# A change to a kernel

A Trainium2 kernel in raw Bass. Each change is traced through the code before it is run; then its result is given, and at the end why.

## The reference

~~~python
import numpy as np
import jax
import jax.numpy as jnp
def _softmax(x, axis=-1):
    return jax.nn.softmax(x, axis=axis)
def _gelu(x):
    return jax.nn.gelu(x, approximate=True)
def _silu(x):
    return jax.nn.silu(x)
def _sigmoid(x):
    return jax.nn.sigmoid(x)
def _layernorm(x, axis=-1, eps=1e-05):
    m = jnp.mean(x, axis=axis, keepdims=True)
    v = jnp.var(x, axis=axis, keepdims=True)
    return (x - m) / jnp.sqrt(v + eps)
def _scatter_add(tgt, idx, src, axis=0):
    return tgt.at[idx].add(src)
def _segment_sum(src, seg, n):
    return jax.ops.segment_sum(src, seg, n)
kernel_name = 'mk_adj_preln_d1_adj_r2_e38114'
def setup_inputs(seed: int=0):
    np.random.seed(seed)
    _w = jnp.asarray
    def _rec_inputs():
        import jax
        import jax.numpy as jnp
        _gk = jax.random.key(seed)
        x = -0.000929 + 1 * jax.random.normal(jax.random.fold_in(_gk, 1), (8192, 128), jnp.float32)
        _w = (1.0 + jnp.arange(8192, dtype=jnp.float32)) ** (-0.5)
        _w = _w / _w.mean()
        _pij = jnp.clip(0.00195312 * _w[:, None] * _w[None, :], 0.0, 1.0)
        _a = jax.random.uniform(jax.random.fold_in(_gk, 2), (8192, 8192)) < _pij
        _a = jnp.logical_or(_a, jnp.eye(8192, dtype=bool))
        _af = _a.astype(jnp.float32)
        _af = _af * jax.random.uniform(jax.random.fold_in(_gk, 3), (8192, 8192), jnp.float32, 0.05, 1)
        adj = _af
        return (x, adj)
    x, adj = _rec_inputs()
    def _L0_gnn_setup():
        import jax, jax.numpy as jnp
        import numpy as np
        N, E, D = (4096, 4096, 128)
        key = jax.random.key(seed)
        k1, k2 = jax.random.split(key)
        X = jax.random.normal(k1, (N, D), dtype=jnp.float32)
        H = jax.random.uniform(k2, (N, E), dtype=jnp.float32)
        return {'X': X, 'H': H}
    _L0_gnn_all = _L0_gnn_setup()
    _L0_gnn_in = {k: v for k, v in _L0_gnn_all.items() if k in ()}
    del _L0_gnn_all
    return {'x': x, 'adj': adj}
def reference(x, adj):
    import jax
    import jax.numpy as jnp
    def _L0_gnn_ref(X, H):
        import jax, jax.numpy as jnp
        import numpy as np
        N, E, D = (4096, 4096, 128)
        msg = jnp.matmul(H.T, X)
        inv_deg = 1.0 / H.sum(axis=0)
        inv_deg = jnp.where(jnp.isinf(inv_deg), 0.0, inv_deg)
        return msg * inv_deg[:, None]
    h = jnp.maximum(_layernorm(x, axis=-1), 0.0)
    x = x + _L0_gnn_ref(h, adj)
    return x
_drawn_inputs = setup_inputs
def setup_inputs(seed=0):
    import zlib
    import numpy as np
    out = dict(_drawn_inputs(seed))
    spreads = {}
    factors = {}
    for name, (base, spread) in spreads.items():
        noise = np.random.default_rng([zlib.crc32(name.encode()), seed]).standard_normal(out[name].shape)
        drawn = base * np.exp(spread * noise) if base else spread * noise
        out[name] = jnp.asarray(drawn.astype(out[name].dtype))
    for name, factor in factors.items():
        out[name] = (out[name] * factor).astype(out[name].dtype)
    return out
~~~

## The kernel

This version passes the check below.

~~~python
from contextlib import ExitStack
import numpy as np
import concourse.bass as bass
from concourse import mybir
ALU = mybir.AluOpType
ACT = mybir.ActivationFunctionType
F32 = mybir.dt.float32
F32R = mybir.dt.float32r
P = 128
EPS = 1e-5
FLT_MAX = float(np.finfo(np.float32).max)
BANKS = 8
BANK = 512
RAW = 6
RING = 3
SPLIT_BANK0 = 0
WHOLE_BANK0 = 3
DEGREE_BANK0 = 5
TURN_BANK = 7
def build_gnn_kernel(nc: bass.Bass, x: bass.AP, adj: bass.AP, out: bass.AP):
    N, D = x.shape
    TILES = N // P
    GROUP_COLS = 2048
    GROUPS = N // GROUP_COLS
    BLOCKS = GROUP_COLS // P
    SPLIT = (10, 12, 12, 12)
    WHOLE = tuple(BLOCKS - s for s in SPLIT)
    SUM_W = D + 1
    WHOLE_BANKS = 2
    PER_BANK = tuple(w // WHOLE_BANKS for w in WHOLE)
    PER_ROUND = BANK // P
    ROUNDS = 3
    POOL_BLOCKS = 4
    POOL_COLS = POOL_BLOCKS * P
    MAX_COLS = max(SPLIT) * P
    HEAD = TILES % RAW
    ITERS = TILES // RAW
    assert D == P and RAW == 6 and RING == 3 and HEAD == 4
    assert all(-(-s // PER_ROUND) == ROUNDS for s in SPLIT) and SPLIT_BANK0 + ROUNDS == WHOLE_BANK0
    assert all(n * WHOLE_BANKS == w and n * SUM_W <= BANK for n, w in zip(PER_BANK, WHOLE))
    assert MAX_COLS - POOL_COLS == 2 * BANK and WHOLE_BANK0 + WHOLE_BANKS == DEGREE_BANK0
    def split_cols(g):
        return SPLIT[g] * P
    def round_blocks(g, r):
        return range(r * PER_ROUND, min((r + 1) * PER_ROUND, SPLIT[g]))
    def round_cols(g, r):
        return r * BANK, min(BANK, split_cols(g) - r * BANK)
    x_parts = [0, HEAD, HEAD + RAW, HEAD + 3 * RAW, HEAD + 5 * RAW, HEAD + 7 * RAW, TILES]
    stretches = [(1, 3), (3, 5), (5, ITERS - 2)]
    x_stretches = [(2, 4), (4, ITERS)]
    adj_tiles = adj.rearrange("(t p) e -> p t e", p=P)
    x_tiles = x.rearrange("(t p) d -> p t d", p=P)
    out_tiles = out.rearrange("(t p) d -> p t d", p=P)
    with ExitStack() as ctx:
        def sb(name, shape, dt=F32):
            return ctx.enter_context(nc.sbuf_tensor(name, shape, dt))
        def sem(name):
            return ctx.enter_context(nc.semaphore(name))
        adj_raw = sb("adj_raw", [P, RAW, GROUP_COLS])
        adj_hi = sb("adj_hi", [P, RING, MAX_COLS], F32R)
        adj_lo = sb("adj_lo", [P, RING, MAX_COLS], F32R)
        x_sb = sb("x_sb", [P, TILES, D])
        h_all = sb("h_all", [P, TILES, 2 * SUM_W])
        h_parts = h_all[:, :, :].rearrange("p t (a w) -> p t a w", w=SUM_W)
        h_rounded = sb("h_rounded", [P, RAW, D], F32R)
        h_fixed = sb("h_fixed", [P, RING, 2, D], F32R)
        deg_pool = sb("deg_pool", [P, 2, POOL_COLS])
        deg_dve = sb("deg_dve", [P, MAX_COLS - POOL_COLS])
        split_sums = sb("split_sums", [P, MAX_COLS])
        whole_sums = sb("whole_sums", [P, WHOLE_BANKS, max(PER_BANK) * SUM_W])
        identity = sb("identity", [P, P])
        one = sb("one", [P, 1])
        stats = sb("stats", [P, RAW, 6])
        moments = sb("moments", [P, RAW, 2])
        var_eps = sb("var_eps", [P, RAW])
        minus_half = sb("minus_half", [P, RAW])
        rstd = sb("rstd", [P, RAW])
        shift = sb("shift", [P, RAW])
        inv_deg = sb("inv_deg", [P, BLOCKS])
        inv_clamped = sb("inv_clamped", [P, BLOCKS])
        inv_finite = sb("inv_finite", [P, BLOCKS])
        inv_used = sb("inv_used", [P, BLOCKS])
        sums = ctx.enter_context(nc.psum_tensor("sums", [P, BANKS, BANK], F32))
        adj_landed = [sem(f"adj_landed{k}") for k in range(RAW)]
        x_landed = [sem(f"x_landed{n}") for n in range(len(x_parts) - 1)]
        hi_ready = sem("hi_ready")
        lo_ready = sem("lo_ready")
        deg_added = sem("deg_added")
        pool_added = sem("pool_added")
        multiplied = sem("multiplied")
        whole_final = sem("whole_final")
        degrees_final = sem("degrees_final")
        degrees_read = sem("degrees_read")
        split_final = sem("split_final")
        whole_copied = sem("whole_copied")
        split_copied = sem("split_copied")
        turned = sem("turned")
        round_finished = sem("round_finished")
        whole_finished = sem("whole_finished")
        constants_set = sem("constants_set")
        ones_set = sem("ones_set")
        head_step = sem("head_step")
        head_var_ready = sem("head_var_ready")
        stats_ready = sem("stats_ready")
        moments_ready = sem("moments_ready")
        var_ready = sem("var_ready")
        rstd_ready = sem("rstd_ready")
        shift_ready = sem("shift_ready")
        relu_ready = sem("relu_ready")
        rounded_ready = sem("rounded_ready")
        h_ready = sem("h_ready")
        inv_step = sem("inv_step")
        stored = sem("stored")
        block = ctx.enter_context(nc.Block())
        def tile_of(i, k):
            return k if i is None else HEAD + RAW * i + k
        def unit(g, i, k):
            return g * TILES + tile_of(i, k)
        def slot(g, i, k, slots):
            return (g * TILES + (k if i is None else HEAD + k)) % slots
        def uses(g, i, k):
            if i is None:
                return (g * TILES + k) // RAW + 1
            return (g * TILES + HEAD + k) // RAW + i + 1
        def wait_back(eng, semaphore, g, i, k, back):
            if g > 0 or not (i is None or isinstance(i, int)) or tile_of(i, k) >= back:
                eng.wait_ge(semaphore, unit(g, i, k) - back + 1)
        def chunk_tiles(i):
            return (0, HEAD) if i is None else (HEAD + RAW * i, RAW)
        def wait_chunk(eng, semaphore, i):
            eng.wait_ge(semaphore, 1 if i is None else i + 2)
        def wait_scale(eng, semaphore, i):
            eng.wait_ge(semaphore, i + 1)
        def whole_bank_sums(g):
            return sums[:, WHOLE_BANK0:WHOLE_BANK0 + WHOLE_BANKS, 0:PER_BANK[g] * SUM_W]
        def degree_columns(g):
            return sums[:, TURN_BANK, 0:SPLIT[g]]
        def degree_sums(g):
            flat = sums[:, DEGREE_BANK0:DEGREE_BANK0 + 2, :].rearrange("p b c -> p (b c)")
            return flat[:, 0:split_cols(g) - POOL_COLS]
        def turn_bank(g, r):
            return TURN_BANK if g < GROUPS - 1 else (DEGREE_BANK0, DEGREE_BANK0 + 1, SPLIT_BANK0)[r]
        @block.sync
        def _(sp):
            def load_adj(g, i, k):
                s = slot(g, i, k, RAW)
                sp.dma_start(adj_raw[:, s, :],
                             adj_tiles[:, tile_of(i, k), g * GROUP_COLS:(g + 1) * GROUP_COLS]
                             ).then_inc(adj_landed[s], 16)
            def reload(g, i, k0, k1):
                for k in range(k0, k1):
                    wait_back(sp, multiplied, g, i, k, RAW)
                    wait_back(sp, deg_added, g, i, k, RAW)
                    wait_back(sp, pool_added, g, i, k, RAW)
                    load_adj(g, i, k)
            def load_x(n):
                rows = slice(x_parts[n], x_parts[n + 1])
                sp.dma_start(x_sb[:, rows, :], x_tiles[:, rows, :]).then_inc(x_landed[n], 16)
            load_x(0)
            reload(0, None, 0, 1)
            load_x(1)
            reload(0, None, 1, 3)
            load_x(2)
            reload(0, None, 3, HEAD)
            reload(0, 0, 0, RAW // 2)
            load_x(3)
            reload(0, 0, RAW // 2, RAW)
            reload(0, 1, 0, RAW)
            for n, (i0, i1) in enumerate(x_stretches):
                load_x(4 + n)
                with sp.Fori(i0, i1) as i:
                    reload(0, i, 0, RAW)
            for g in range(1, GROUPS):
                reload(g, None, 0, HEAD)
                with sp.Fori(0, 4) as i:
                    reload(g, i, 0, RAW)
                sp.wait_ge(whole_finished, g)
                sp.wait_ge(round_finished, ROUNDS * g)
                sp.dma_start(out_tiles[:, (g - 1) * BLOCKS:g * BLOCKS, :],
                             x_sb[:, (g - 1) * BLOCKS:g * BLOCKS, :]).then_inc(stored, 16)
                with sp.Fori(4, ITERS) as i:
                    reload(g, i, 0, RAW)
            t0 = (GROUPS - 1) * BLOCKS
            sp.wait_ge(whole_finished, GROUPS)
            t1 = t0 + SPLIT[GROUPS - 1]
            sp.dma_start(out_tiles[:, t1:, :], x_sb[:, t1:, :]).then_inc(stored, 16)
            for r in range(ROUNDS):
                sp.wait_ge(round_finished, ROUNDS * (GROUPS - 1) + r + 1)
                blocks = round_blocks(GROUPS - 1, r)
                rows = slice(t0 + blocks.start, t0 + blocks.stop)
                sp.dma_start(out_tiles[:, rows, :], x_sb[:, rows, :]).then_inc(stored, 16)
            sp.wait_ge(stored, 16 * (GROUPS + ROUNDS))
        @block.gpsimd
        def _(pool):
            def add_degrees(g, i, k):
                part = deg_pool[:, g % 2, :]
                adj_cols = adj_raw[:, slot(g, i, k, RAW), 0:POOL_COLS]
                pool.wait_ge(adj_landed[slot(g, i, k, RAW)], 16 * uses(g, i, k))
                if i is None and k == 0:
                    if g >= 2:
                        pool.wait_ge(degrees_final, g - 1)
                    nc.gpsimd.tensor_copy(part, adj_cols).then_inc(pool_added, 1)
                else:
                    wait_back(pool, pool_added, g, i, k, 1)
                    nc.gpsimd.tensor_tensor(part, part, adj_cols, ALU.add).then_inc(pool_added, 1)
            def chunk_rstd(i):
                wait_scale(pool, var_ready, i)
                wait_scale(pool, relu_ready, i)
                nc.gpsimd.tensor_tensor(rstd[:, :], var_eps[:, :], minus_half[:, :],
                                        ALU.pow).then_inc(rstd_ready, 1)
            nc.gpsimd.memset(identity[:, :], 0.0).then_inc(constants_set, 1)
            nc.gpsimd.memset(minus_half[:, :], -0.5).then_inc(constants_set, 1)
            nc.gpsimd.memset(one[:, :], 1.0).then_inc(ones_set, 1)
            pool.wait_ge(constants_set, 2)
            nc.gpsimd.affine_select(out=identity[:, :], in_=identity[:, :], compare_op=ALU.not_equal,
                                    fill=1.0, base=0, pattern=[[-1, P]],
                                    channel_multiplier=1).then_inc(ones_set, 1)
            pool.wait_ge(head_var_ready, 1)
            nc.gpsimd.tensor_tensor(rstd[:, 0:HEAD], var_eps[:, 0:HEAD], minus_half[:, 0:HEAD],
                                    ALU.pow).then_inc(head_step, 1)
            for k in range(HEAD):
                add_degrees(0, None, k)
                if k == 2:
                    chunk_rstd(0)
            with pool.Fori(0, ITERS - 1) as i:
                for k in range(RAW):
                    add_degrees(0, i, k)
                    if k == 0:
                        chunk_rstd(i + 1)
            for k in range(RAW):
                add_degrees(0, ITERS - 1, k)
            for g in range(1, GROUPS):
                for k in range(HEAD):
                    add_degrees(g, None, k)
                with pool.Fori(0, ITERS) as i:
                    for k in range(RAW):
                        add_degrees(g, i, k)
        @block.scalar
        def _(act):
            def normalise(i):
                t0, n = chunk_tiles(i)
                for k in range(n):
                    last = nc.scalar.activation(h_all[:, t0 + k, 0:D], x_sb[:, t0 + k, :], ACT.Relu,
                                                bias=shift[:, k:k + 1], scale=rstd[:, k:k + 1])
                last.then_inc(relu_ready, 1)
            def round_h(i):
                t0, n = chunk_tiles(i)
                nc.scalar.activation(h_rounded[:, 0:n, :], h_all[:, bass.ds(t0, n), 0:D],
                                     ACT.Copy).then_inc(rounded_ready, 1)
            def round_adj(g, i, k):
                s = slot(g, i, k, RING)
                act.wait_ge(adj_landed[slot(g, i, k, RAW)], 16 * uses(g, i, k))
                wait_back(act, multiplied, g, i, k, RING)
                nc.scalar.activation(adj_hi[:, s, 0:split_cols(g)],
                                     adj_raw[:, slot(g, i, k, RAW), 0:split_cols(g)],
                                     ACT.Copy).then_inc(hi_ready, 1)
            def fix_h(g, i, k):
                nc.scalar.activation(h_fixed[:, slot(g, i, k, RING), :, :],
                                     h_parts[:, tile_of(i, k), :, 0:D],
                                     ACT.Copy).then_inc(hi_ready, 1)
            def round_and_fix(g, i, k):
                round_adj(g, i, k)
                fix_h(g, i, k)
            def copy_whole(g):
                act.wait_ge(whole_final, g + 1)
                if g > 0:
                    act.wait_ge(whole_finished, g)
                nc.scalar.activation(whole_sums[:, :, 0:PER_BANK[g] * SUM_W], whole_bank_sums(g),
                                     ACT.Copy).then_inc(whole_copied, 1)
            def copy_split(g):
                if g > 0:
                    act.wait_ge(turned, ROUNDS * g)
                for r in range(ROUNDS):
                    if r < ROUNDS - 1:
                        act.wait_ge(split_final, (ROUNDS - 1) * g + r + 1)
                    else:
                        act.wait_ge(multiplied, (g + 1) * TILES)
                    c, w = round_cols(g, r)
                    nc.scalar.activation(split_sums[:, c:c + w], sums[:, SPLIT_BANK0 + r, 0:w],
                                         ACT.Copy).then_inc(split_copied, 1)
            def iteration(g, i, next_h=False):
                for k in range(RAW):
                    if next_h and k == 2:
                        wait_scale(act, shift_ready, i + 1)
                    if next_h and k == 3:
                        wait_chunk(act, relu_ready, i + 1)
                    if g == 0 and k == 0:
                        wait_chunk(act, h_ready, i)
                    round_and_fix(g, i, k)
                    if next_h and k == 2:
                        normalise(i + 1)
                    if next_h and k == 3:
                        round_h(i + 1)
            round_adj(0, None, 0)
            act.wait_ge(relu_ready, 1)
            round_h(None)
            wait_chunk(act, h_ready, None)
            fix_h(0, None, 0)
            for k in range(1, HEAD):
                round_and_fix(0, None, k)
            act.wait_ge(shift_ready, 1)
            normalise(0)
            act.wait_ge(relu_ready, 2)
            round_h(0)
            with act.Fori(0, ITERS - 1) as i:
                iteration(0, i, True)
            iteration(0, ITERS - 1)
            for g in range(1, GROUPS):
                for k in range(HEAD):
                    if k == 2:
                        copy_whole(g - 1)
                        copy_split(g - 1)
                    round_and_fix(g, None, k)
                with act.Fori(0, ITERS) as i:
                    iteration(g, i)
            copy_split(GROUPS - 1)
        @block.vector
        def _(dve):
            def head_relu():
                dve.wait_ge(x_landed[0], 16)
                for k in range(HEAD):
                    nc.vector.bn_stats(stats[:, k, :], x_sb[:, k, :]).then_inc(head_step, 1)
                for k in range(HEAD):
                    dve.wait_ge(head_step, k + 1)
                    nc.vector.bn_aggr(moments[:, k, :], stats[:, k, :]).then_inc(head_step, 1)
                dve.wait_ge(head_step, 2 * HEAD)
                nc.vector.tensor_scalar(var_eps[:, 0:HEAD], moments[:, 0:HEAD, 1], EPS, None,
                                        ALU.add).then_inc(head_var_ready, 1)
                for k in range(HEAD):
                    nc.vector.tensor_scalar(h_all[:, k, 0:D], x_sb[:, k, :], moments[:, k, 0:1],
                                            None, ALU.subtract).then_inc(head_step, 1)
                dve.wait_ge(head_step, 3 * HEAD + 1)
                for k in range(HEAD):
                    last = nc.vector.tensor_scalar(h_all[:, k, 0:D], h_all[:, k, 0:D],
                                                   rstd[:, k:k + 1], 0.0, ALU.mult, ALU.max)
                last.then_inc(relu_ready, 1)
            def chunk_stats(i):
                t0, n = chunk_tiles(i)
                for k in range(n):
                    last = nc.vector.bn_stats(stats[:, k, :], x_sb[:, t0 + k, :])
                last.then_inc(stats_ready, 1)
            def chunk_moments():
                for k in range(RAW):
                    last = nc.vector.bn_aggr(moments[:, k, :], stats[:, k, :])
                last.then_inc(moments_ready, 1)
            def variance(i):
                wait_scale(dve, moments_ready, i)
                nc.vector.tensor_scalar(var_eps[:, :], moments[:, :, 1], EPS, None,
                                        ALU.add).then_inc(var_ready, 1)
            def offset(i):
                wait_scale(dve, rstd_ready, i)
                nc.vector.scalar_tensor_tensor(out=shift[:, :], in0=moments[:, :, 0], scalar=-1.0,
                                               in1=rstd[:, :], op0=ALU.mult,
                                               op1=ALU.mult).then_inc(shift_ready, 1)
            def chunk_h_lo(i):
                t0, n = chunk_tiles(i)
                wait_chunk(dve, rounded_ready, i)
                nc.vector.tensor_tensor(h_all[:, bass.ds(t0, n), SUM_W:SUM_W + D],
                                        h_all[:, bass.ds(t0, n), 0:D],
                                        h_rounded[:, 0:n, :].bitcast(F32), ALU.subtract).then_inc(h_ready, 1)
            def split_adj(g, i, k):
                s, raw = slot(g, i, k, RING), slot(g, i, k, RAW)
                dve.wait_ge(hi_ready, 2 * unit(g, i, k) + 1)
                wait_back(dve, multiplied, g, i, k, RING)
                cols = split_cols(g)
                nc.vector.tensor_tensor(adj_lo[:, s, 0:cols], adj_raw[:, raw, 0:cols],
                                        adj_hi[:, s, 0:cols].bitcast(F32),
                                        ALU.subtract).then_inc(lo_ready, 1)
            def add_degrees(g, i, k):
                part = degree_sums(g)
                adj_cols = adj_raw[:, slot(g, i, k, RAW), POOL_COLS:split_cols(g)]
                wait_back(dve, deg_added, g, i, k, 1)
                if i is None and k == 0:
                    nc.vector.tensor_copy(part, adj_cols).then_inc(deg_added, 1)
                elif isinstance(i, int) and i == ITERS - 1 and k == RAW - 1:
                    if g > 0:
                        dve.wait_ge(degrees_final, g)
                    nc.vector.tensor_tensor(deg_dve[:, 0:split_cols(g) - POOL_COLS], adj_cols, part,
                                            ALU.add).then_inc(deg_added, 1)
                else:
                    nc.vector.tensor_tensor(part, adj_cols, part, ALU.add).then_inc(deg_added, 1)
            steps = [0]
            def step(instruction):
                steps[0] += 1
                instruction.then_inc(inv_step, 1)
                dve.wait_ge(inv_step, steps[0])
            def inverse(reciprocals, b0, banks, per_bank):
                def used(values):
                    return values[:, b0:b0 + banks * per_bank].rearrange("p (b j) -> p b j", j=per_bank)
                reciprocals(used(inv_deg))
                step(nc.vector.tensor_scalar(used(inv_clamped), used(inv_deg), FLT_MAX, -FLT_MAX,
                                             ALU.min, ALU.max))
                step(nc.vector.tensor_tensor(used(inv_finite), used(inv_deg), used(inv_clamped),
                                             ALU.is_equal))
                step(nc.vector.tensor_tensor(used(inv_used), used(inv_clamped), used(inv_finite),
                                             ALU.mult))
            def finish_block(g, b, total):
                rows = g * BLOCKS + b
                return nc.vector.scalar_tensor_tensor(
                    out=x_sb[:, rows, :], in0=total, scalar=inv_used[:, b:b + 1], in1=x_sb[:, rows, :],
                    op0=ALU.mult, op1=ALU.add)
            def finish_whole(g, bank_sums):
                whole = bank_sums.rearrange("p b (j w) -> p b j w", w=SUM_W)
                def reciprocals(to):
                    step(nc.vector.reciprocal(to, whole[:, :, :, D]))
                inverse(reciprocals, SPLIT[g], WHOLE_BANKS, PER_BANK[g])
                for j in range(WHOLE[g]):
                    last = finish_block(g, SPLIT[g] + j, whole[:, j // PER_BANK[g], j % PER_BANK[g], 0:D])
                last.then_inc(whole_finished, 1)
            def inverse_split(g):
                def reciprocals(to):
                    dve.wait_ge(degrees_final, g + 1)
                    nc.vector.reciprocal(to, degree_columns(g).rearrange("p (b j) -> p b j", b=1)
                                         ).then_inc(degrees_read, 1)
                    dve.wait_ge(degrees_read, g + 1)
                inverse(reciprocals, 0, 1, SPLIT[g])
            def finish_round(g, r):
                dve.wait_ge(turned, ROUNDS * g + r + 1)
                for j, b in enumerate(round_blocks(g, r)):
                    last = finish_block(g, b, sums[:, turn_bank(g, r), j * P:(j + 1) * P])
                last.then_inc(round_finished, 1)
            def finish_during(g, t):
                if t == 2:
                    dve.wait_ge(whole_copied, g + 1)
                    finish_whole(g, whole_sums[:, :, 0:PER_BANK[g] * SUM_W])
                if t == 5:
                    inverse_split(g)
                if t in (9, 13, 17):
                    finish_round(g, (t - 9) // 4)
            def iteration(g, i, next_h=False, later_h=False, finish=False):
                for k in range(RAW):
                    split_adj(g, i, k)
                    if next_h and k == 0:
                        variance(i + 1)
                    if next_h and k == 1:
                        offset(i + 1)
                    if later_h and k == 4:
                        chunk_stats(i + 2)
                    if later_h and k == 5:
                        wait_scale(dve, stats_ready, i + 2)
                    add_degrees(g, i, k)
                    if next_h and k == 3:
                        chunk_h_lo(i + 1)
                    if later_h and k == 5:
                        chunk_moments()
                    if finish:
                        finish_during(g - 1, HEAD + RAW * i + k)
            nc.vector.memset(h_all[:, :, D:D + 1], 1.0).then_inc(ones_set, 1)
            head_relu()
            chunk_h_lo(None)
            split_adj(0, None, 0)
            add_degrees(0, None, 0)
            dve.wait_ge(x_landed[1], 16)
            chunk_stats(0)
            split_adj(0, None, 1)
            dve.wait_ge(stats_ready, 1)
            chunk_moments()
            add_degrees(0, None, 1)
            variance(0)
            split_adj(0, None, 2)
            add_degrees(0, None, 2)
            dve.wait_ge(x_landed[2], 16)
            chunk_stats(1)
            offset(0)
            split_adj(0, None, 3)
            dve.wait_ge(shift_ready, 1)
            dve.wait_ge(stats_ready, 2)
            chunk_moments()
            add_degrees(0, None, 3)
            chunk_h_lo(0)
            iteration(0, 0, True, True)
            for n, (i0, i1) in enumerate(stretches):
                dve.wait_ge(x_landed[3 + n], 16)
                with dve.Fori(i0, i1) as i:
                    iteration(0, i, True, True)
            iteration(0, ITERS - 2, True)
            iteration(0, ITERS - 1)
            for g in range(1, GROUPS):
                for k in range(HEAD):
                    split_adj(g, None, k)
                    add_degrees(g, None, k)
                    finish_during(g - 1, k)
                for i in range(3):
                    iteration(g, i, finish=True)
                with dve.Fori(3, ITERS - 1) as i:
                    iteration(g, i)
                iteration(g, ITERS - 1)
            g = GROUPS - 1
            dve.wait_ge(whole_final, GROUPS)
            finish_whole(g, whole_bank_sums(g))
            inverse_split(g)
            for r in range(ROUNDS):
                finish_round(g, r)
        @block.tensor
        def _(pe):
            WARM_UP = 22
            def nothing(j):
                pass
            def multiply_whole(g, i, k, first, last):
                if first and g > 0:
                    pe.wait_ge(whole_copied, g)
                raw, t = slot(g, i, k, RAW), tile_of(i, k)
                for j in range(WHOLE[g]):
                    c = split_cols(g) + j * P
                    w = (j % PER_BANK[g]) * SUM_W
                    mm = nc.tensor.matmul(sums[:, WHOLE_BANK0 + j // PER_BANK[g], w:w + SUM_W],
                                          adj_raw[:, raw, c:c + P], h_all[:, t, 0:SUM_W],
                                          start=first and j % PER_BANK[g] == 0, stop=last,
                                          skip_group_check=True)
                if last:
                    mm.then_inc(whole_final, 1)
            def multiply_split(g, i, k, first, last, between=nothing):
                s = slot(g, i, k, RING)
                h_hi, h_low = h_fixed[:, s, 0, :], h_fixed[:, s, 1, :]
                products = ((h_hi, adj_hi), (h_low, adj_hi), (h_hi, adj_lo))
                if last:
                    order = [(p, b) for b in range(ROUNDS) for p in range(3)]
                else:
                    order = [(p, b) for p in range(3) for b in range(ROUNDS)]
                for j, (p, b) in enumerate(order):
                    weights, moving = products[p]
                    if first and g > 0 and p == 0:
                        pe.wait_ge(split_copied, ROUNDS * (g - 1) + b + 1)
                    if j == order.index((2, 0)):
                        pe.wait_ge(lo_ready, unit(g, i, k) + 1)
                    c, w = round_cols(g, b)
                    mm = nc.tensor.matmul(sums[:, SPLIT_BANK0 + b, 0:w], weights, moving[:, s, c:c + w],
                                          start=first and p == 0, stop=last and p == 2,
                                          skip_group_check=True)
                    if last and p == 2 and b < ROUNDS - 1:
                        mm.then_inc(split_final, 1)
                    between(j)
                return mm
            def multiply(g, i, k, first=False, last=False, between=nothing):
                if g == 0 and k == 0:
                    wait_chunk(pe, relu_ready, i)
                pe.wait_ge(hi_ready, 2 * unit(g, i, k) + 1)
                multiply_whole(g, i, k, first, last)
                pe.wait_ge(hi_ready, 2 * unit(g, i, k) + 2)
                multiply_split(g, i, k, first, last, between).then_inc(multiplied, 1)
            def sum_degrees(g, j):
                part = (deg_pool[:, g % 2, j * P:(j + 1) * P] if j < POOL_BLOCKS
                        else deg_dve[:, (j - POOL_BLOCKS) * P:(j - POOL_BLOCKS + 1) * P])
                if j == 0:
                    pe.wait_ge(deg_added, (g + 1) * TILES)
                    pe.wait_ge(pool_added, (g + 1) * TILES)
                    if g > 0:
                        pe.wait_ge(round_finished, ROUNDS * g)
                mm = nc.tensor.matmul(degree_columns(g)[:, j:j + 1], part, one[:, :],
                                      start=True, stop=True, skip_group_check=True)
                if j == SPLIT[g] - 1:
                    mm.then_inc(degrees_final, 1)
            def turn_block(g, r, j):
                b = round_blocks(g, r)[j]
                if j == 0:
                    pe.wait_ge(split_copied, ROUNDS * g + r + 1)
                    if g < GROUPS - 1 and r == 0:
                        pe.wait_ge(degrees_read, g + 1)
                    if g < GROUPS - 1 and r > 0:
                        pe.wait_ge(round_finished, ROUNDS * g + r)
                mm = nc.tensor.transpose(sums[:, turn_bank(g, r), j * P:(j + 1) * P],
                                         split_sums[:, b * P:(b + 1) * P], identity[:, :])
                if b == round_blocks(g, r)[-1]:
                    mm.then_inc(turned, 1)
            def finish_between(g, t):
                def between(j):
                    if t in (1, 2) and j < 6 and 6 * (t - 1) + j < SPLIT[g]:
                        sum_degrees(g, 6 * (t - 1) + j)
                    if t in (6, 10, 14) and j < len(round_blocks(g, (t - 6) // 4)):
                        turn_block(g, (t - 6) // 4, j)
                return between
            def between_last(j):
                if 2 * j < SPLIT[GROUPS - 1]:
                    for d in range(2 * j, 2 * j + 2):
                        sum_degrees(GROUPS - 1, d)
                if j == 5:
                    for d in range(PER_ROUND):
                        turn_block(GROUPS - 1, 0, d)
            pe.wait_ge(ones_set, 3)
            for _ in range(WARM_UP):
                mm = nc.tensor.matmul(sums[:, TURN_BANK, 0:P], identity[:, :], identity[:, :],
                                      start=True, stop=True, skip_group_check=True)
            for g in range(GROUPS):
                for k in range(HEAD):
                    multiply(g, None, k, first=(k == 0),
                             between=finish_between(g - 1, k) if g > 0 else nothing)
                i0 = 0
                if g > 0:
                    i0 = 2
                    for i in range(i0):
                        for k in range(RAW):
                            multiply(g, i, k, between=finish_between(g - 1, HEAD + RAW * i + k))
                with pe.Fori(i0, ITERS - 1) as i:
                    for k in range(RAW):
                        multiply(g, i, k)
                for k in range(RAW - 1):
                    multiply(g, ITERS - 1, k)
                multiply(g, ITERS - 1, RAW - 1, last=True,
                         between=between_last if g == GROUPS - 1 else nothing)
            for r in range(1, ROUNDS):
                for j in range(len(round_blocks(GROUPS - 1, r))):
                    turn_block(GROUPS - 1, r, j)
_INS = ["x", "adj"]
_OUTS = [((8192, 128), "float32")]
def kernel(**inputs):
    import numpy as _np
    import concourse.bacc as _bacc
    from concourse import mybir as _mybir
    from concourse.bass_utils import run_bass_kernel_spmd as _run
    nc = _bacc.Bacc("TRN2", target_bir_lowering=False, num_devices=1)
    arrays, args = {}, []
    for name in _INS:
        a = _np.ascontiguousarray(inputs[name])
        arrays[f"in_{name}_dram"] = a
        args.append(nc.dram_tensor(f"in_{name}_dram", a.shape, _mybir.dt.from_np(a.dtype), kind="ExternalInput").ap())
    for i, (shape, dtype) in enumerate(_OUTS):
        dt = _mybir.dt.from_np(_np.dtype(dtype))
        args.append(nc.dram_tensor(f"out_{i}_dram", shape, dt, kind="ExternalOutput").ap())
    build_gnn_kernel(nc, *args)
    r = _run(nc, [arrays], core_ids=[0])
    return r.results[0]["out_0_dram"]
~~~

## The check

Each version is built for the chip and then run in the instruction-level simulator with its race detector on. The run must end, and the outputs must be finite and agree with the reference within bounds. A version can fail by a data race, a semaphore race, a deadlock, NaN or inf, wrong values, a read of memory that it has not written, or a refusal by the build. The simulator fills memory that was never written with NaN and refuses most reads of bytes that still belong to an earlier tile.

## Change 1, to the kernel above

~~~diff
--- before.py
+++ after.py
@@ -30,17 +30,19 @@
     PER_BANK = tuple(w // WHOLE_BANKS for w in WHOLE)
     PER_ROUND = BANK // P
     ROUNDS = 3
-    POOL_BLOCKS = 4
-    POOL_COLS = POOL_BLOCKS * P
+    POOL_BLOCKS = (2, 4, 4, 4)
     MAX_COLS = max(SPLIT) * P
     HEAD = TILES % RAW
     ITERS = TILES // RAW
     assert D == P and RAW == 6 and RING == 3 and HEAD == 4
     assert all(-(-s // PER_ROUND) == ROUNDS for s in SPLIT) and SPLIT_BANK0 + ROUNDS == WHOLE_BANK0
     assert all(n * WHOLE_BANKS == w and n * SUM_W <= BANK for n, w in zip(PER_BANK, WHOLE))
-    assert MAX_COLS - POOL_COLS == 2 * BANK and WHOLE_BANK0 + WHOLE_BANKS == DEGREE_BANK0
+    assert all((s - n) * P <= 2 * BANK for s, n in zip(SPLIT, POOL_BLOCKS))
+    assert WHOLE_BANK0 + WHOLE_BANKS == DEGREE_BANK0
     def split_cols(g):
         return SPLIT[g] * P
+    def pool_cols(g):
+        return POOL_BLOCKS[g] * P
     def round_blocks(g, r):
         return range(r * PER_ROUND, min((r + 1) * PER_ROUND, SPLIT[g]))
     def round_cols(g, r):
@@ -64,8 +66,8 @@
         h_parts = h_all[:, :, :].rearrange("p t (a w) -> p t a w", w=SUM_W)
         h_rounded = sb("h_rounded", [P, RAW, D], F32R)
         h_fixed = sb("h_fixed", [P, RING, 2, D], F32R)
-        deg_pool = sb("deg_pool", [P, 2, POOL_COLS])
-        deg_dve = sb("deg_dve", [P, MAX_COLS - POOL_COLS])
+        deg_pool = sb("deg_pool", [P, 2, max(POOL_BLOCKS) * P])
+        deg_dve = sb("deg_dve", [P, 2 * BANK])
         split_sums = sb("split_sums", [P, MAX_COLS])
         whole_sums = sb("whole_sums", [P, WHOLE_BANKS, max(PER_BANK) * SUM_W])
         identity = sb("identity", [P, P])
@@ -74,6 +76,9 @@
         moments = sb("moments", [P, RAW, 2])
         var_eps = sb("var_eps", [P, RAW])
         minus_half = sb("minus_half", [P, RAW])
+        row_sum = sb("row_sum", [P, RAW])
+        square_sum = sb("square_sum", [P, RAW])
+        neg_mean = sb("neg_mean", [P, RAW])
         rstd = sb("rstd", [P, RAW])
         shift = sb("shift", [P, RAW])
         inv_deg = sb("inv_deg", [P, BLOCKS])
@@ -84,6 +89,7 @@
         adj_landed = [sem(f"adj_landed{k}") for k in range(RAW)]
         x_landed = [sem(f"x_landed{n}") for n in range(len(x_parts) - 1)]
         hi_ready = sem("hi_ready")
+        fixed_ready = sem("fixed_ready")
         lo_ready = sem("lo_ready")
         deg_added = sem("deg_added")
         pool_added = sem("pool_added")
@@ -103,6 +109,9 @@
         head_var_ready = sem("head_var_ready")
         stats_ready = sem("stats_ready")
         moments_ready = sem("moments_ready")
+        sums_ready = sem("sums_ready")
+        mean_ready = sem("mean_ready")
+        squares_ready = sem("squares_ready")
         var_ready = sem("var_ready")
         rstd_ready = sem("rstd_ready")
         shift_ready = sem("shift_ready")
@@ -137,7 +146,7 @@
             return sums[:, TURN_BANK, 0:SPLIT[g]]
         def degree_sums(g):
             flat = sums[:, DEGREE_BANK0:DEGREE_BANK0 + 2, :].rearrange("p b c -> p (b c)")
-            return flat[:, 0:split_cols(g) - POOL_COLS]
+            return flat[:, 0:split_cols(g) - pool_cols(g)]
         def turn_bank(g, r):
             return TURN_BANK if g < GROUPS - 1 else (DEGREE_BANK0, DEGREE_BANK0 + 1, SPLIT_BANK0)[r]
         @block.sync
@@ -193,8 +202,8 @@
         @block.gpsimd
         def _(pool):
             def add_degrees(g, i, k):
-                part = deg_pool[:, g % 2, :]
-                adj_cols = adj_raw[:, slot(g, i, k, RAW), 0:POOL_COLS]
+                part = deg_pool[:, g % 2, 0:pool_cols(g)]
+                adj_cols = adj_raw[:, slot(g, i, k, RAW), 0:pool_cols(g)]
                 pool.wait_ge(adj_landed[slot(g, i, k, RAW)], 16 * uses(g, i, k))
                 if i is None and k == 0:
                     if g >= 2:
@@ -203,11 +212,14 @@
                 else:
                     wait_back(pool, pool_added, g, i, k, 1)
                     nc.gpsimd.tensor_tensor(part, part, adj_cols, ALU.add).then_inc(pool_added, 1)
-            def chunk_rstd(i):
+            def chunk_scale(i):
                 wait_scale(pool, var_ready, i)
                 wait_scale(pool, relu_ready, i)
                 nc.gpsimd.tensor_tensor(rstd[:, :], var_eps[:, :], minus_half[:, :],
                                         ALU.pow).then_inc(rstd_ready, 1)
+                wait_scale(pool, rstd_ready, i)
+                nc.gpsimd.tensor_tensor(shift[:, :], neg_mean[:, :], rstd[:, :],
+                                        ALU.mult).then_inc(shift_ready, 1)
             nc.gpsimd.memset(identity[:, :], 0.0).then_inc(constants_set, 1)
             nc.gpsimd.memset(minus_half[:, :], -0.5).then_inc(constants_set, 1)
             nc.gpsimd.memset(one[:, :], 1.0).then_inc(ones_set, 1)
@@ -221,12 +233,12 @@
             for k in range(HEAD):
                 add_degrees(0, None, k)
                 if k == 2:
-                    chunk_rstd(0)
+                    chunk_scale(0)
             with pool.Fori(0, ITERS - 1) as i:
                 for k in range(RAW):
                     add_degrees(0, i, k)
                     if k == 0:
-                        chunk_rstd(i + 1)
+                        chunk_scale(i + 1)
             for k in range(RAW):
                 add_degrees(0, ITERS - 1, k)
             for g in range(1, GROUPS):
@@ -237,6 +249,21 @@
                         add_degrees(g, i, k)
         @block.scalar
         def _(act):
+            def sum_rows(i, k0, k1):
+                t0 = chunk_tiles(i)[0]
+                for k in range(k0, k1):
+                    last = nc.scalar.activation(h_all[:, t0 + k, 0:D], x_sb[:, t0 + k, :], ACT.Copy,
+                                                accum_out=row_sum[:, k:k + 1])
+                if k1 == RAW:
+                    last.then_inc(sums_ready, 1)
+            def sum_squares(i, k0, k1):
+                t0 = chunk_tiles(i)[0]
+                for k in range(k0, k1):
+                    last = nc.scalar.activation(h_all[:, t0 + k, 0:D], x_sb[:, t0 + k, :], ACT.Square,
+                                                bias=neg_mean[:, k:k + 1],
+                                                accum_out=square_sum[:, k:k + 1])
+                if k1 == RAW:
+                    last.then_inc(squares_ready, 1)
             def normalise(i):
                 t0, n = chunk_tiles(i)
                 for k in range(n):
@@ -257,7 +284,7 @@
             def fix_h(g, i, k):
                 nc.scalar.activation(h_fixed[:, slot(g, i, k, RING), :, :],
                                      h_parts[:, tile_of(i, k), :, 0:D],
-                                     ACT.Copy).then_inc(hi_ready, 1)
+                                     ACT.Copy).then_inc(fixed_ready, 1)
             def round_and_fix(g, i, k):
                 round_adj(g, i, k)
                 fix_h(g, i, k)
@@ -278,19 +305,32 @@
                     c, w = round_cols(g, r)
                     nc.scalar.activation(split_sums[:, c:c + w], sums[:, SPLIT_BANK0 + r, 0:w],
                                          ACT.Copy).then_inc(split_copied, 1)
-            def iteration(g, i, next_h=False):
+            def iteration(g, i):
                 for k in range(RAW):
-                    if next_h and k == 2:
+                    round_and_fix(g, i, k)
+            def first_iteration(i, next_h=False, later_h=False):
+                for k in range(RAW):
+                    if k == 1:
+                        wait_chunk(act, h_ready, i)
+                    if next_h and k == 3:
                         wait_scale(act, shift_ready, i + 1)
+                    if next_h and k == 4:
+                        wait_chunk(act, relu_ready, i + 1)
+                    if later_h and k == 4:
+                        wait_scale(act, mean_ready, i)
+                    round_adj(0, i, k)
+                    if k == 1:
+                        fix_h(0, i, 0)
+                    if k > 0:
+                        fix_h(0, i, k)
+                    if later_h and k < 2:
+                        sum_rows(i + 2, 3 * k, 3 * k + 3)
                     if next_h and k == 3:
-                        wait_chunk(act, relu_ready, i + 1)
-                    if g == 0 and k == 0:
-                        wait_chunk(act, h_ready, i)
-                    round_and_fix(g, i, k)
-                    if next_h and k == 2:
                         normalise(i + 1)
-                    if next_h and k == 3:
+                    if next_h and k == 4:
                         round_h(i + 1)
+                    if later_h and k >= 4:
+                        sum_squares(i + 2, 3 * k - 12, 3 * k - 9)
             round_adj(0, None, 0)
             act.wait_ge(relu_ready, 1)
             round_h(None)
@@ -302,9 +342,14 @@
             normalise(0)
             act.wait_ge(relu_ready, 2)
             round_h(0)
-            with act.Fori(0, ITERS - 1) as i:
-                iteration(0, i, True)
-            iteration(0, ITERS - 1)
+            act.wait_ge(x_landed[2], 16)
+            first_iteration(0, True, True)
+            for n, (i0, i1) in enumerate(stretches):
+                act.wait_ge(x_landed[3 + n], 16)
+                with act.Fori(i0, i1) as i:
+                    first_iteration(i, True, True)
+            first_iteration(ITERS - 2, True)
+            first_iteration(ITERS - 1)
             for g in range(1, GROUPS):
                 for k in range(HEAD):
                     if k == 2:
@@ -343,15 +388,22 @@
                 for k in range(RAW):
                     last = nc.vector.bn_aggr(moments[:, k, :], stats[:, k, :])
                 last.then_inc(moments_ready, 1)
-            def variance(i):
+            def head_scale(i):
                 wait_scale(dve, moments_ready, i)
+                if i > 0:
+                    wait_scale(dve, shift_ready, i - 1)
+                nc.vector.tensor_scalar(neg_mean[:, :], moments[:, :, 0], -1.0, None, ALU.mult)
                 nc.vector.tensor_scalar(var_eps[:, :], moments[:, :, 1], EPS, None,
                                         ALU.add).then_inc(var_ready, 1)
-            def offset(i):
-                wait_scale(dve, rstd_ready, i)
-                nc.vector.scalar_tensor_tensor(out=shift[:, :], in0=moments[:, :, 0], scalar=-1.0,
-                                               in1=rstd[:, :], op0=ALU.mult,
-                                               op1=ALU.mult).then_inc(shift_ready, 1)
+            def negative_mean(i):
+                wait_scale(dve, sums_ready, i - 2)
+                wait_scale(dve, shift_ready, i - 1)
+                nc.vector.tensor_scalar(neg_mean[:, :], row_sum[:, :], -1.0 / D, None,
+                                        ALU.mult).then_inc(mean_ready, 1)
+            def variance(i):
+                wait_scale(dve, squares_ready, i - 2)
+                nc.vector.tensor_scalar(var_eps[:, :], square_sum[:, :], 1.0 / D, EPS,
+                                        ALU.mult, ALU.add).then_inc(var_ready, 1)
             def chunk_h_lo(i):
                 t0, n = chunk_tiles(i)
                 wait_chunk(dve, rounded_ready, i)
@@ -360,7 +412,7 @@
                                         h_rounded[:, 0:n, :].bitcast(F32), ALU.subtract).then_inc(h_ready, 1)
             def split_adj(g, i, k):
                 s, raw = slot(g, i, k, RING), slot(g, i, k, RAW)
-                dve.wait_ge(hi_ready, 2 * unit(g, i, k) + 1)
+                dve.wait_ge(hi_ready, unit(g, i, k) + 1)
                 wait_back(dve, multiplied, g, i, k, RING)
                 cols = split_cols(g)
                 nc.vector.tensor_tensor(adj_lo[:, s, 0:cols], adj_raw[:, raw, 0:cols],
@@ -368,14 +420,14 @@
                                         ALU.subtract).then_inc(lo_ready, 1)
             def add_degrees(g, i, k):
                 part = degree_sums(g)
-                adj_cols = adj_raw[:, slot(g, i, k, RAW), POOL_COLS:split_cols(g)]
+                adj_cols = adj_raw[:, slot(g, i, k, RAW), pool_cols(g):split_cols(g)]
                 wait_back(dve, deg_added, g, i, k, 1)
                 if i is None and k == 0:
                     nc.vector.tensor_copy(part, adj_cols).then_inc(deg_added, 1)
                 elif isinstance(i, int) and i == ITERS - 1 and k == RAW - 1:
                     if g > 0:
                         dve.wait_ge(degrees_final, g)
-                    nc.vector.tensor_tensor(deg_dve[:, 0:split_cols(g) - POOL_COLS], adj_cols, part,
+                    nc.vector.tensor_tensor(deg_dve[:, 0:split_cols(g) - pool_cols(g)], adj_cols, part,
                                             ALU.add).then_inc(deg_added, 1)
                 else:
                     nc.vector.tensor_tensor(part, adj_cols, part, ALU.add).then_inc(deg_added, 1)
@@ -427,24 +479,22 @@
                     inverse_split(g)
                 if t in (9, 13, 17):
                     finish_round(g, (t - 9) // 4)
-            def iteration(g, i, next_h=False, later_h=False, finish=False):
+            def iteration(g, i, finish=False):
                 for k in range(RAW):
                     split_adj(g, i, k)
-                    if next_h and k == 0:
-                        variance(i + 1)
-                    if next_h and k == 1:
-                        offset(i + 1)
-                    if later_h and k == 4:
-                        chunk_stats(i + 2)
-                    if later_h and k == 5:
-                        wait_scale(dve, stats_ready, i + 2)
                     add_degrees(g, i, k)
-                    if next_h and k == 3:
-                        chunk_h_lo(i + 1)
-                    if later_h and k == 5:
-                        chunk_moments()
                     if finish:
                         finish_during(g - 1, HEAD + RAW * i + k)
+            def first_iteration(i, next_h=False, later_h=False):
+                for k in range(RAW):
+                    split_adj(0, i, k)
+                    if next_h and k == 0 and not (isinstance(i, int) and i == 0):
+                        variance(i + 1)
+                    if later_h and k == 1:
+                        negative_mean(i + 2)
+                    add_degrees(0, i, k)
+                    if next_h and k == 4:
+                        chunk_h_lo(i + 1)
             nc.vector.memset(h_all[:, :, D:D + 1], 1.0).then_inc(ones_set, 1)
             head_relu()
             chunk_h_lo(None)
@@ -456,25 +506,22 @@
             dve.wait_ge(stats_ready, 1)
             chunk_moments()
             add_degrees(0, None, 1)
-            variance(0)
+            head_scale(0)
             split_adj(0, None, 2)
             add_degrees(0, None, 2)
             dve.wait_ge(x_landed[2], 16)
             chunk_stats(1)
-            offset(0)
             split_adj(0, None, 3)
-            dve.wait_ge(shift_ready, 1)
             dve.wait_ge(stats_ready, 2)
             chunk_moments()
             add_degrees(0, None, 3)
             chunk_h_lo(0)
-            iteration(0, 0, True, True)
-            for n, (i0, i1) in enumerate(stretches):
-                dve.wait_ge(x_landed[3 + n], 16)
-                with dve.Fori(i0, i1) as i:
-                    iteration(0, i, True, True)
-            iteration(0, ITERS - 2, True)
-            iteration(0, ITERS - 1)
+            head_scale(1)
+            first_iteration(0, True, True)
+            with dve.Fori(1, ITERS - 2) as i:
+                first_iteration(i, True, True)
+            first_iteration(ITERS - 2, True)
+            first_iteration(ITERS - 1)
             for g in range(1, GROUPS):
                 for k in range(HEAD):
                     split_adj(g, None, k)
@@ -534,13 +581,13 @@
             def multiply(g, i, k, first=False, last=False, between=nothing):
                 if g == 0 and k == 0:
                     wait_chunk(pe, relu_ready, i)
-                pe.wait_ge(hi_ready, 2 * unit(g, i, k) + 1)
+                pe.wait_ge(hi_ready, unit(g, i, k) + 1)
                 multiply_whole(g, i, k, first, last)
-                pe.wait_ge(hi_ready, 2 * unit(g, i, k) + 2)
+                pe.wait_ge(fixed_ready, unit(g, i, k) + 1)
                 multiply_split(g, i, k, first, last, between).then_inc(multiplied, 1)
             def sum_degrees(g, j):
-                part = (deg_pool[:, g % 2, j * P:(j + 1) * P] if j < POOL_BLOCKS
-                        else deg_dve[:, (j - POOL_BLOCKS) * P:(j - POOL_BLOCKS + 1) * P])
+                part = (deg_pool[:, g % 2, j * P:(j + 1) * P] if j < POOL_BLOCKS[g]
+                        else deg_dve[:, (j - POOL_BLOCKS[g]) * P:(j - POOL_BLOCKS[g] + 1) * P])
                 if j == 0:
                     pe.wait_ge(deg_added, (g + 1) * TILES)
                     pe.wait_ge(pool_added, (g + 1) * TILES)
~~~

### Trace

1. Hunks in order.
- `POOL_BLOCKS = (2, 4, 4, 4)`, `pool_cols(g)`: column split of degree sums per group; asserts changed.
- `deg_pool` [P,2,512], `deg_dve` [P,1024]: same sizes as before.
- New `row_sum`, `square_sum`, `neg_mean` [P,6]; semaphores `fixed_ready`, `sums_ready`, `mean_ready`, `squares_ready`.
- Pool: `chunk_scale` adds the `shift` product.
- Scalar: `sum_rows`, `sum_squares` with `accum_out`, writing scratch into `h_all`; `fix_h` increments `fixed_ready`; new `first_iteration`.
- Vector: `head_scale`, `negative_mean`, `variance` from sums; `offset` removed; `first_iteration`; x waits of the stretches moved to scalar.
- PE: `hi_ready` at unit+1, `fixed_ready` at unit+1, `POOL_BLOCKS[g]`.

2. Shapes. TILES 64, HEAD 4, ITERS 10. SPLIT minus POOL_BLOCKS: 8, 8, 8, 8 blocks, so 1024 columns each, which is 2*BANK. `degree_sums(g)` is flat[:, 0:1024] for all groups, banks 5 and 6. `deg_dve` is 1024 wide. Previously g=0 had 768. `sum_degrees(0, j)`: j 0,1 from the pool part, j 2..9 from `deg_dve` blocks 0..7. Consistent. The adj columns 256:1280 for g=0 are 1024. Closed. The flat two-bank operand was used at 1024 for g≥1 already.

3. Space. adj_raw 6*2048*4=49152; adj_hi and adj_lo 3*1536*4=18432 each, 36864; x_sb 32768; h_all 64*258*4=66048; h_rounded 3072; h_fixed 3072; deg_pool 4096; deg_dve 4096; split_sums 6144; whole_sums: PER_BANK (3,2,2,2), 2*3*129*4=3096; identity 512. Sum: 49152+36864=86016; +32768=118784; +66048=184832; +6144=190976; +8192=199168; +6144=205312; +3096=208408; +512=208920. Small ones: one 4, stats 144, moments 48, var_eps/minus_half/rstd/shift 96, four inv 256: 548, so 209468. New: 3*24=72, giving 209540. The limit is about 208 KiB. Even with each small tile padded to 32 bytes the growth is 96 bytes, with about 3 KiB left. It fits.

4. Semaphore count: adj_landed 6, x_landed 7-1=6, and about 36 single ones including the four new. Under the 256 on the core, of which some are reserved.

5. Does scalar see x before reading it? `x_parts` = 0,4,10,22,34,46,64. Chunk i covers tiles 4+6i..9+6i. Part 1 = chunk 0, part 2 = chunks 1,2, part 3 = chunks 3,4, part 4 = chunks 5,6, part 5 = chunks 7,8,9. `first_iteration(0)` sums chunk 2: `act.wait_ge(x_landed[2], 16)`. Stretch (1,3): chunks 3,4 after x_landed[3]. (3,5): chunks 5,6 after [4]. (5,8): chunks 7,8,9 after [5]. Scalar `normalise(0)` reads chunk 0 after `shift_ready`≥1, which descends from vector's wait on x_landed[1]; a transitive order. Vector reads of x_sb later (`finish_block`) in group 1 at t=2: rows 0..15 written, x_landed observed transitively. Part 5 rows 46..63 are finished by group 2 on; rows written g*16+b. In-place writes on x_sb against scalar reads of those rows (sum_squares, normalise): vector in group 1 has waited on `hi_ready` of later units, which scalar issues after; but completion order matters: relu_ready counts completion of the last normalise. ScalarE is strict FIFO, and vector waited rounded_ready (issued after) for every chunk. Closed.

6. `hi_ready` alone. Scalar increments once per round_adj in tile order; vector waits unit+1, PE unit+1. In `first_iteration` order is round_adj(0), round_adj(1), fix_h(0), fix_h(1), then round_adj(2), fix_h(2). `fixed_ready` increments in tile order 0,1,... so unit+1 is right. Head: round_adj 0, fix 0, then 1..3. Count 4+6i+k+1 holds; groups ≥1 both per tile.

Does round_adj(k=1) before fix_h(k=0) deadlock? round_adj(0,i,1) waits `multiplied` ≥ unit-3+1, i.e. tile 2+6i done (tile 5+6i, back 3). PE has done tiles up to 3+6i before needing fix of 4+6i. No cycle.

7. `fix_h` writes h_fixed slot unit%3. Its WAR on PE's matmul of unit-3: round_adj of the same unit waited. fix_h(0,i,0) follows round_adj(0), which waited for unit-3. Good. The RAW of `h_fixed`: PE waits fixed_ready. Where does `h_ready` stand? `wait_chunk(act, h_ready, i)` at k==1, before both fixes. Chunk_h_lo(i) is issued by vector at iteration i-1, k==4, after `add_degrees`. It needs rounded_ready i+2: round_h(i) on scalar at iteration i-1, k==4 after fix_h(4). Vector at k=4 first needs hi_ready for k=4: available. Scalar then does sum_squares, and round_adj(5). No cycle: vector waits scalar at an earlier point. Before iteration i k=1, scalar's h_ready wait needs vector to pass split_adj(k=0..4) of i-1, all depend on earlier scalar. Fine.

`round_h(i+1)` writes h_rounded at iteration i, k=4; the prior reader is chunk_h_lo(i) (vector). Scalar waited h_ready for i at k==1 in iteration i. Closed.

8. `normalise(i+1)` at k=3 reads `shift` and `rstd` after shift_ready ≥ i+2. shift_ready's increment follows rstd wait in Pool. Closed. Pool's overwrite of rstd: `wait_scale(pool, relu_ready, i)` is relu_ready ≥ i+1: chunk i-1 normalised (None is 1, 0 is 2). For i=0: ≥1, head done. Shift too is read only by normalise. Pool reads `neg_mean` after var_ready i; neg_mean written by vector before var: in `head_scale`, the tensor_scalar on neg_mean has no increment; var_eps write follows and increments var_ready.

Question: does that order hold? Pool waits var_ready, incremented by the later vector instruction. Vector is strict FIFO in-order, and the passing code relies on `last.then_inc` for groups such as bn_stats; the skill's VectorE page says the next op does not start until the pipe empties, except for the non-held window, with reads of tail stale. Completion of the later instruction after the earlier one is the accumulated FIFO. Same-engine completion in order is what `last.then_inc(stats_ready, 1)` rests on. Taken as ordered.

9. Scalar reads neg_mean as `bias` in sum_squares after mean_ready ≥ i+1. `negative_mean(i+2)` increments once per iteration i from 0: after iteration i's call the value is i+1. Matches. head_scale does not touch mean_ready, and chunks 0,1 use moments. Good.

`sums_ready`: `wait_scale(dve, sums_ready, i-2)` with argument i+2 gives ≥ i+1; scalar increments once per first_iteration with later_h (k1==RAW at k=1: 3*1+3=6). k=0: (0,3), k=1: (3,6). sum_squares k=4: (0,3); k=5: (3,6), increment. `variance(i+1)` waits squares_ready ≥ (i+1-2)+1 = i; at iteration i≥1, scalar has completed i increments in iterations 0..i-1. i=1 computes chunk 2. Chunk numbers match. At iteration 8: variance(9), squares_ready ≥ 8: iterations 0..7. ok. Iteration 0 skips; var_ready for chunk 1 comes from head_scale(1). var_ready counts: 1, 2, then iteration 1 gives 3 for chunk 2. ok. In Fori(1, 8), `i` is not int so the skip does not apply; correct.

10. neg_mean WAR. `negative_mean(i+2)` in iteration i overwrites neg_mean of chunk i+1, read by Pool's shift of chunk i+1: `wait_scale(dve, shift_ready, i-1)` with argument i+2 gives shift_ready ≥ i+2: chunk i+1's shift done. And by sum_squares for chunk i+1, implied by variance(i+1)'s squares wait. For i=0: shift of chunk 1 ≥2. Pool chunk_scale(1) is in pool iteration 0, k==0: needs var_ready ≥2, relu_ready ≥2. relu 2 = normalise(0), done before scalar's first_iteration. No cycle. Progress for general i: vector at iteration i k=1 waits Pool's chunk_scale(i+1), which needs var_ready (vector k=0 of the same iteration) and relu_ready ≥ i+2 = normalise(i) in iteration i-1. Good. Pool add_degrees(i,0) needs landing and previous only.

head_scale(1): waits shift_ready ≥1; Pool chunk_scale(0) occurs after k==2 head, needing var_ready 1, relu 1. Good. var_eps overwrite by head_scale(1): Pool read it in rstd(0), ahead of shift 0. Covered. variance(i+1) for i≥1 overwrites var_eps, last read by rstd of chunk i; vector waited shift_ready ≥ i+1 in negative_mean(i+1) at iteration i-1. Closed.

11. row_sum WAR: sum_rows(i+2) on scalar iteration i, k=0 overwrites row_sum read by negative_mean(i+1) in iteration i-1. Scalar waited mean_ready ≥ i at iteration i-1 k=4. Closed. square_sum: sum_squares(i+2) at iteration i, k=4 overwrites what variance(i+1) read at vector iteration i, k=0. Scalar waited shift_ready ≥ i+2 at k=3, which follows var_ready i+2. Closed; also mean_ready.

12. Vector `moments` WAR: head_scale(0) reads moments; chunk_moments for chunk 1 is later on vector, behind the wait for stats_ready ≥2, whose increment is on a vector instruction issued after head_scale(0). head_scale(1) reads moments after moments_ready ≥2. Is chunk 1's stats overwriting before chunk 0's aggregator? In order, and moments_ready 1 was awaited. Removed offset(0) read moments and `rstd`.

head_scale(0) writes all of var_eps, including 0:4; Pool's head read of var_eps 0:4 must be done: vector waited head_step ≥13 in head_relu. Closed. rstd overwritten after relu_ready ≥1.

13. The scratch writes to `h_all[:, t0+k, 0:D]`: sum_rows writes, sum_squares overwrites, normalise overwrites; all scalar, same engine WAW. No reader between. The memset at column D is disjoint (0:D). sum_squares reads x_sb, not h_all. The same-engine WAW is ordered by scalar's own waits: mean_ready, which follows sums_ready, between sum_rows and sum_squares; shift_ready, which follows squares_ready, between sum_squares and normalise. PE reads h_all of tile only after relu_ready i+2, which now means normalise's completion. Chunk i+2's scratch is far from any read. Round_h reads after wait relu_ready. Closed.

Chunk i+2 scratch tile bounds: i=7 gives chunk 9, tiles 58..63. ok.

14. accum_out semantics: row_sum gets sum of x; does it start fresh per instruction, or accumulate on the old? The tables page says the accumulator output adds the results along the free dim. Three activations each with own column. Square of x + bias: (x-mean)^2; scale default 1. Sum/128 is the variance. ACT.Copy with accum_out and no bias: legal per "the accumulator output" for any table; Copy with id 128 gets special operand handling, untested with accum_out in printed code. bias as AP with Square fine. fp32 precision is fine.

15. PE start: `wait_chunk(pe, relu_ready, i)` at k==0: fine. Now PE's matmul_whole of tile reads adj_raw after hi_ready only: the landing is implied by round_adj's wait. Same as before.

Reload by sync of adj_raw waits multiplied, deg_added, pool_added. Scalar's read of adj_raw in round_adj is covered via multiplied; vector's split_adj via lo_ready to PE. Unchanged. Degree handoff: `deg_dve` for g overwritten after degrees_final ≥ g. Unchanged. deg_pool g%2 for g=2 covers 512 wide while g=0 used 256; tensor_copy first. Fine.

16. PSUM banks: vector degree sums in banks 5-6 for g=0 now use both fully; scalar and PE use 0-4 and 7 there. Warm-up uses bank 7. Last group turns into bank 5,6 after deg_added ≥ 256, unchanged.

17. Scalar waits `x_landed` mid-stream versus sync order: load_x(4) comes after reload(0,1,...). stretch (3,5) on scalar needs x_landed[4], issued by sync after reload of iteration 1, whose reload waits `multiplied` of tile 4+6+5-6=9, i.e. iteration 0. Scalar reaches it after iteration 2. load_x(5) follows reload iterations 2,3, needing multiplied through iteration 2; scalar waits at iteration 5. load_x(3) is inside iteration 0, needing at most tile 6-6=0 multiplied; first wait after iteration 0. x_landed[2]: before adj tile 3. No deadlock.

18. One more cycle: scalar iteration i k=4 waits mean_ready ≥ i+1, vector at k=1 of iteration i: needs hi_ready k=1, sums_ready (scalar k=1), shift_ready i+2. Scalar issues sum_rows before. Vector split_adj(k=1) waits multiplied of tile unit-3. Fine. Scalar k=3 waits shift_ready i+2: Pool, needing var i+2 from vector k=0. Fine.

19. Same-engine read-after-write on scalar across sum_rows/sum_squares: accumulators are consumed by vector only. Is the accumulator write completed when `last` increments? The page treats an accumulator output on VectorE as a second instruction; for ScalarE the Trainium skill does not say, and the increment rides on the activation builder's result. The remaining doubt is there and in the earlier accumulations' in-order finish.

20. Weighing. All new counts agree, all overwrites have a wait, space fits. The riskiest new access is `neg_mean`, rewritten while Pool and scalar read it; `wait_scale(dve, shift_ready, i - 1)` together with the squares wait closes it. The forecast is a pass, with slight doubt on the `accum_out` forms.

Verdict before the run: it passes the check (chance of passing: 84 in 100).

### Result

The version passed the check. It also gave the right result on a Trainium2 chip.

## Why change 1 passed

A near version failed with a data race:

~~~text
RaceCondition: Single-core race (core 0)
READ(h_fixed) without proper synchronization with prior op WRITE(h_fixed) which is Activation instruction #22, but this READ is only synchronized with Activation instructions through #21.
Prior Instruction I-1189 : ACT Activation out=[dt.float32r@h_fixed_set+256:[[768, 128], [1, 256]]] in=[dt.float32@h_all_set+1032:[[16512, 128], [129, 2], [1, 128]], 0, 1, 0] func=ActivationFunctionType.Copy  update:S[hi_ready]++1
[cut]
~~~

From that version to this one:

~~~diff
--- before.py
+++ after.py
@@ -90,4 +90,5 @@
         x_landed = [sem(f"x_landed{n}") for n in range(len(x_parts) - 1)]
         hi_ready = sem("hi_ready")
+        fixed_ready = sem("fixed_ready")
         lo_ready = sem("lo_ready")
         deg_added = sem("deg_added")
@@ -284,5 +285,5 @@
                 nc.scalar.activation(h_fixed[:, slot(g, i, k, RING), :, :],
                                      h_parts[:, tile_of(i, k), :, 0:D],
-                                     ACT.Copy).then_inc(hi_ready, 1)
+                                     ACT.Copy).then_inc(fixed_ready, 1)
             def round_and_fix(g, i, k):
                 round_adj(g, i, k)
@@ -317,5 +318,5 @@
                         wait_chunk(act, relu_ready, i + 1)
                     if later_h and k == 4:
-                        wait_scale(act, mean_ready, i + 1)
+                        wait_scale(act, mean_ready, i)
                     round_adj(0, i, k)
                     if k == 1:
@@ -412,5 +413,5 @@
             def split_adj(g, i, k):
                 s, raw = slot(g, i, k, RING), slot(g, i, k, RAW)
-                dve.wait_ge(hi_ready, 2 * unit(g, i, k) + 1)
+                dve.wait_ge(hi_ready, unit(g, i, k) + 1)
                 wait_back(dve, multiplied, g, i, k, RING)
                 cols = split_cols(g)
@@ -581,7 +582,7 @@
                 if g == 0 and k == 0:
                     wait_chunk(pe, relu_ready, i)
-                pe.wait_ge(hi_ready, 2 * unit(g, i, k) + 1)
+                pe.wait_ge(hi_ready, unit(g, i, k) + 1)
                 multiply_whole(g, i, k, first, last)
-                pe.wait_ge(hi_ready, 2 * unit(g, i, k) + 2)
+                pe.wait_ge(fixed_ready, unit(g, i, k) + 1)
                 multiply_split(g, i, k, first, last, between).then_inc(multiplied, 1)
             def sum_degrees(g, j):
~~~

The easiest place to break is the swapped order in scalar `first_iteration`: `round_adj(0, i, 1)` is issued before `fix_h(0, i, 0)`. With the swap, a count shared by both kinds of instruction has to be recounted: the old `2 * unit(g, i, k) + 2` no longer names `fix_h(0, i, 0)`. Here `fix_h` increments `fixed_ready` alone, in tile order, and `pe.wait_ge(fixed_ready, unit(g, i, k) + 1)` names exactly that tile's write.

The near version counted both on `hi_ready`. Tiles 0 to 3 give 8. Then `round_adj` of tile 4 makes 9, `round_adj` of tile 5 makes 10, and `fix_h` of tile 4 makes 11. The tensor engine waited for `2 * unit(g, i, k) + 2`, which is 10 for tile 4, so it could read `h_fixed` one scalar instruction early. The message agrees: the input offset 1032 is 4 × 258, tile 4; the output offset 256 is slot 4 % 3 = 1; the read is covered through #21, the write is #22. The reader is not printed; likely it is the matmul taking `h_hi`. The rule, that a wait covers only the increments its count needs, comes from the code and the message.

The near version's `wait_scale(act, mean_ready, i + 1)` needs i+2 increments when only i+1 can exist, a likely deadlock; the message shown reports the race, so the run does not show it.

The trace in hindsight. Step 6 decided it, with `fixed_ready` "in tile order"; it never asked what one shared count would do. Step 9 recounts `mean_ready` correctly.

False: step 4, "about 36 single ones"; the kernel declares 32, harmless. Step 5, "in group 1 at t=2: rows 0..15 written"; t == 2 writes rows 10 to 15, rows 0 to 9 come at t 9, 13 and 17. Loose rather than false: step 5, "rows 46..63 are finished by group 2 on"; rows 46 and 47 are finished during group 3, 48 to 63 after its loops.

Step 8 takes in-order completion of the `neg_mean` write partly from reliance by passing code. The check accepts it; one right chip result does not prove the order. The `accum_out` doubt of step 14 is settled for these forms by check and chip; for the order doubted in step 19 the check accepts it, and the one chip result is again no proof.

To carry over. When a change reorders instructions of two kinds that increment one semaphore, recount which instruction meets each wait on the first reordered trip; a separate semaphore per kind keeps the counts independent of their interleaving.
